# A change to a kernel

A Trainium2 kernel in raw Bass. Each change is traced through the code before it is run; then its result is given, and at the end why.

## The inputs

From the reference program:

~~~python
kernel_name = 'mk_seq_preln_d2_jaxref_r8_2b0eb3'
~~~

The reference program's inputs, by name, type and shape:

~~~text
L0_attn_x: float32 [4, 1024, 128]
L0_attn_ln1_g: float32 [128]
L0_attn_ln1_b: float32 [128]
L0_attn_Wq: float32 [128, 1024]
L0_attn_bq: float32 [1024]
L0_attn_Wk: float32 [128, 1024]
L0_attn_bk: float32 [1024]
L0_attn_Wv: float32 [128, 1024]
L0_attn_bv: float32 [1024]
L0_attn_Wg: float32 [128, 1024]
L0_attn_bg: float32 [1024]
L0_attn_decay_logit: float32 [16]
L0_attn_Wo: float32 [1024, 128]
L0_attn_bo: float32 [128]
L0_attn_ln2_g: float32 [128]
L0_attn_ln2_b: float32 [128]
L0_attn_W1: float32 [128, 512]
L0_attn_b1: float32 [512]
L0_attn_W2: float32 [512, 128]
L0_attn_b2: float32 [128]
L0_ffn_Wg: float32 [128, 16]
L0_ffn_bg: float32 [16]
L0_ffn_bias: float32 [16]
L0_ffn_W1: float32 [16, 128, 256]
L0_ffn_b1: float32 [16, 256]
L0_ffn_W2: float32 [16, 256, 128]
L0_ffn_b2: float32 [16, 128]
L1_attn_Wq: float32 [128, 128]
L1_attn_bq: float32 [128]
L1_attn_Wk: float32 [128, 128]
L1_attn_bk: float32 [128]
L1_attn_Wv: float32 [128, 128]
L1_attn_bv: float32 [128]
L1_attn_Wo: float32 [128, 128]
L1_attn_bo: float32 [128]
L1_ffn_Wq: float32 [128, 128]
L1_ffn_bq: float32 [128]
L1_ffn_Wk: float32 [128, 128]
L1_ffn_bk: float32 [128]
L1_ffn_Wv: float32 [128, 128]
L1_ffn_bv: float32 [128]
L1_ffn_Wo: float32 [128, 128]
L1_ffn_bo: float32 [128]
L1_ffn_Wg: float32 [128, 8]
L1_ffn_bg: float32 [8]
L1_ffn_W1: float32 [8, 128, 512]
L1_ffn_b1: float32 [8, 512]
L1_ffn_W2: float32 [8, 512, 128]
L1_ffn_b2: float32 [8, 128]
L1_ffn_g1: float32 [128]
L1_ffn_be1: float32 [128]
L1_ffn_g2: float32 [128]
L1_ffn_be2: float32 [128]
~~~

## The kernel

This version passes the check below. Parts that the changes do not touch are left out, as marked.

~~~python
import numpy as np
import concourse.bass as bass
from concourse import mybir
from contextlib import ExitStack, contextmanager
F32 = mybir.dt.float32
F32R = mybir.dt.float32r
U32 = mybir.dt.uint32
ALU = mybir.AluOpType
ACT = mybir.ActivationFunctionType
AX = mybir.AxisListType
B, L, D = 4, 1024, 128
P = 128
NT = L // P
HALF = 512
NH = L // HALF
TPH = HALF // P
CH = 16 * 64 // P
FF = 512 // P
HEADS, DH = 16, 8
GH = 4
NG = HEADS // GH
GR = GH * DH
VE = DH + 1
VW = 32
ROWS_QK = 3 * DH + 1
PART_STORES = 6
KT = 64
KM = KT // GR
EPS = 1e-5
# ... lines 30 to 36 left out
NCOLS = at
ROWS = {name: i for i, name in enumerate(("bo", "b2", "att0_bv", "att0_bo", "att1_bv", "att1_bo",
                                          "g1", "be1", "g2", "be2"))}
GATES = {name: i for i, name in enumerate(("moe0_bg", "moe0_bias", "moe1_bg"))}
FIRST_LOADS = 12
INV = 8
PLACES = 8
SLOT_TILES = 80
# ... lines 45 to 49 left out
NCONSTS = at
@contextmanager
def stage(nc, *names):
    with ExitStack() as ctx:
        sems = [ctx.enter_context(nc.semaphore(n)) for n in names]
        with nc.Block() as block:
            yield (block, *sems)
        numbers = sorted(s.num for s in sems)
        first = 0
        for n in range(1, len(numbers) + 1):
            if n == len(numbers) or numbers[n] != numbers[n - 1] + 1:
                nc.gpsimd.sem_clear(range(numbers[first], numbers[n - 1] + 1))
                first = n
        nc.all_engine_barrier()
def chain(eng, sem):
    done = [0]
    def link(ins):
        done[0] += 1
        ins.then_inc(sem, 1)
        eng.wait_ge(sem, done[0])
    return link
NORM = ("step", "var_ready", "std_ready", "tile_ready", "turned", "y_copied")
def norm_vector(dve, t, sems, src, dst, twice=None, row_gain=None, row_shift=None):
# ... lines 73 to 77 left out
        last = dve.bn_stats(t["stats"][:, i, :], src[:, i, :])
    link(last)
    for i in range(NT):
        last = dve.bn_aggr(t["mv"][:, i, :], t["stats"][:, i, :])
    link(last)
    last = dve.tensor_scalar(t["var"][:, 0, :], t["mv"][:, :, 1], EPS, None, ALU.add)
    if twice is not None:
        last = dve.tensor_scalar(t["var"][:, 1, :], t["mv"][:, :, 1], 1 + EPS, EPS * EPS, ALU.mult, ALU.add)
# ... lines 86 to 92 left out
    for way, to in ((1, twice), (0, dst)):
        if to is None:
            continue
        for i in range(NT):
            last = dve.tensor_scalar(to[:, i, :], src[:, i, :], t["mv"][:, i, 0:1], t["rstd"][:, way, i:i + 1],
                                     ALU.subtract, ALU.mult)
            if row_gain is None and way == ways - 1:
                last.then_inc(tile_ready, 1)
    if row_gain is not None:
# ... lines 102 to 104 left out
def norm_scalar_root(act, t, sems, ways=1):
    act.wait_ge(sems[1], 1)
    act.activation(t["std"][:, 0:ways, :], t["var"][:, 0:ways, :], ACT.Sqrt).then_inc(sems[2], 1)
def norm_scalar_copy(act, t, sems, dst_t, gain=None, shift=None, bank0=0):
    turned, y_copied = sems[4:6]
    for h in range(NH):
        act.wait_ge(turned, TPH * (h + 1))
        out, bank = dst_t[:, h * HALF:(h + 1) * HALF], t["psum"][:, bank0 + h, :]
        if gain is None:
            act.activation(out, bank, ACT.Copy).then_inc(y_copied, 1)
        else:
            act.activation(out, bank, ACT.Identity, scale=gain, bias=shift).then_inc(y_copied, 1)
def norm_tensor(pe, t, sems, dst, bank0=0):
    for i in range(NT):
        pe.wait_ge(sems[3], i + 1)
        pe.transpose(t["psum"][:, bank0 + i // TPH, (i % TPH) * P:(i % TPH + 1) * P], dst[:, i, :],
                     t["ident"][:, :]).then_inc(sems[4], 1)
def split_inputs(act, t, sems, high):
    for h in range(NH):
        act.wait_ge(sems[5], h + 1)
        s = slice(h * HALF, (h + 1) * HALF)
        act.activation(t["y_high"][:, s], t["y_f"][:, s], ACT.Copy).then_inc(high, 1)
def take_low_inputs(dve, t, high):
    for h in range(NH):
        dve.wait_ge(high, h + 1)
        s = slice(h * HALF, (h + 1) * HALF)
        dve.tensor_tensor(t["y_low"][:, s], t["y_f"][:, s], t["y_high"][:, s].bitcast(F32), ALU.subtract)
def recurrence_start(nc, t, w):
    with stage(nc, *NORM, "high", "w_high") as (block, *sems, high, w_high):
        @block.sync
        def _(sp):
            sp.wait_ge(t["first_loaded"], 16 * (FIRST_LOADS - 4))
        @block.vector
        def _(dve):
            norm_vector(dve, t, sems, t["x"](), t["xn"], twice=t["yn"])
            for i in range(4):
                dve.wait_ge(w_high, i + 1)
                dve.tensor_tensor(w.low[:, i, :], t["ffh"][:, i, :], w.high[:, i, :].bitcast(F32),
                                  ALU.subtract)
            take_low_inputs(dve, t, high)
        @block.scalar
        def _(act):
            norm_scalar_root(act, t, sems, 2)
            act.wait_ge(t["weights_loaded"], 16 * 4)
            for i in range(4):
                act.activation(w.high[:, i, :], t["ffh"][:, i, :], ACT.Copy).then_inc(w_high, 1)
            norm_scalar_copy(act, t, sems, t["y_f"], t["col"]("ln1_g"), t["col"]("ln1_b"))
            split_inputs(act, t, sems, high)
        @block.tensor
        def _(pe):
            norm_tensor(pe, t, sems, t["yn"])
def recurrence(nc, t, w):
    units = [(c, h) for c in range(CH) for h in range(NH)]
    NB, LAG, BANKS = 3, 2, 6
    psum, col = t["psum"], t["col"]
    with stage(nc, *NORM, "proj_done", "act_used", "dve_used", "scanned", "gated", "out_done", "x_added", "x_summed") as \
            (block, *sems, proj_done, act_used, dve_used, scanned, gated, out_done, x_added, x_summed):
        @block.tensor
        def _(pe):
            def project(u):
                c, h = units[u]
                for i, m in enumerate((2, 1, 3, 0)):
                    n = 4 * u + i
                    if n >= BANKS:
                        u0, i0 = divmod(n - BANKS, 4)
                        pe.wait_ge(dve_used if i0 % 2 else act_used, 2 * u0 + i0 // 2 + 1)
                    for k, (a, y) in enumerate(((w.high, "y_high"), (w.high, "y_low"), (w.low, "y_high"))):
                        last = pe.matmul(psum[:, n % BANKS, :], a[:, m, c * P:(c + 1) * P],
                                         t[y][:, h * HALF:(h + 1) * HALF], start=(k == 0), stop=(k == 2))
                    last.then_inc(proj_done, 1)
            def output(u):
                c, h = units[u]
                pe.wait_ge(gated, u + 1)
                for i in range(TPH):
                    last = pe.matmul(psum[:, BANKS + h, i * P:(i + 1) * P], t["gated"][:, u % NB, i * P:(i + 1) * P],
                                     w.o[:, c, :], start=(c == 0 and i == 0), stop=(c == CH - 1),
                                     skip_group_check=True)
                last.then_inc(out_done, 1)
            for u in range(len(units) + LAG):
# ... lines 184 to 204 left out
        def _(dve):
            for u, (c, h) in enumerate(units):
# ... lines 207 to 213 left out
                if h:
                    dve.wait_ge(scanned, u)
                start = t["state"][:, (u - 1) % 2, HALF - 1:HALF] if h else 0.0
                dve.tensor_tensor_scan(t["state"][:, u % 2, :], t["decay"][:, c:c + 1].to_broadcast([P, HALF]),
                                       t["kv"][:, u % 2, :], start, ALU.mult, ALU.add).then_inc(scanned, 1)
                dve.wait_ge(proj_done, 4 * u + 4)
# ... lines 220 to 223 left out
            for h in range(NH):
                dve.wait_ge(out_done, len(units) - NH + h + 1)
                s = slice(h * TPH, (h + 1) * TPH)
                dve.scalar_tensor_tensor(t["x2"][:, s, :], psum[:, BANKS + h, :].rearrange("p (a d) -> p a d", d=D),
                                         64 ** -0.5, t["x2"][:, s, :], ALU.mult, ALU.add).then_inc(x_summed, 1)
# ... lines 229 to 231 left out
        def _(pool):
            pool.tensor_tensor(t["x2"][:, :, :], t["xn"][:, :, :], t["row"]("bo"), ALU.add).then_inc(x_added, 1)
            for u in range(len(units)):
                pool.wait_ge(scanned, u + 1)
                pool.wait_ge(dve_used, 2 * u + 2)
                if u >= NB:
                    pool.wait_ge(out_done, u - NB + 1)
                pool.tensor_tensor(t["gated"][:, u % NB, :], t["state"][:, u % 2, :], t["qg"][:, u % 2, :],
                                   ALU.mult).then_inc(gated, 1)
def feed_forward(nc, t, w):
    psum, col = t["psum"], t["col"]
    with stage(nc, *NORM, "high", "hidden", "gelued", "out_done", "x_step") as \
            (block, *sems, high, hidden, gelued, out_done, x_step):
        @block.tensor
        def _(pe):
            for n in range(FF * NH):
                f, h = n // NH, n % NH
                if n >= 4:
                    pe.wait_ge(gelued, n - 3)
                pe.matmul(psum[:, n % 4, :], w.w1[:, f * P:(f + 1) * P], t["y_t"][:, h * HALF:(h + 1) * HALF],
                          start=True, stop=True).then_inc(hidden, 1)
            norm_tensor(pe, t, sems, t["yn"], 4)
            pe.wait_ge(gelued, FF * NH)
# ... lines 255 to 261 left out
        def _(act):
            norm_scalar_root(act, t, sems, 2)
            for n in range(FF * NH):
                f, h = n // NH, n % NH
                act.wait_ge(hidden, n + 1)
                act.activation(t["ffh"][:, f, h * HALF:(h + 1) * HALF], psum[:, n % 4, :], ACT.Gelu,
                               bias=col("b1", f)).then_inc(gelued, 1)
            norm_scalar_copy(act, t, sems, t["y_f"], t["col"]("ln1_g"), t["col"]("ln1_b"), 4)
            split_inputs(act, t, sems, high)
        @block.gpsimd
        def _(pool):
            link = chain(pool, x_step)
            link(pool.tensor_tensor(t["x"](), t["x"](), t["x2"][:, :, :], ALU.add))
            link(pool.tensor_tensor(t["x"](), t["x"](), t["row"]("b2"), ALU.add))
        @block.vector
        def _(dve):
            norm_vector(dve, t, sems, t["x_next"](), t["xn"], twice=t["yn"])
            take_low_inputs(dve, t, high)
            dve.wait_ge(x_step, 2)
            for h in range(NH):
                dve.wait_ge(out_done, TPH * (h + 1))
                s = slice(h * TPH, (h + 1) * TPH)
                dve.tensor_tensor(t["x"](h * TPH, TPH), psum[:, 6 + h, :].rearrange("p (a d) -> p a d", d=D),
                                  t["x"](h * TPH, TPH), ALU.add)
def pick_two(dve, link, t, layer, E, to_exp, exped):
    lg, mx, ix, sel, wt, tmp = (t[k] for k in ("lg", "mx8", "ix8", "sel", "wt", "tmp2"))
    L3 = [P, B * NT, E]
    if layer:
        link(dve.tensor_reduce(tmp[:, :, 0], lg[:, :, :], AX.X, ALU.max))
        dve.tensor_tensor(lg[:, :, :], lg[:, :, :], tmp[:, :, 0:1].to_broadcast(L3), ALU.subtract).then_inc(to_exp, 1)
        dve.wait_ge(exped, 1)
        link(dve.tensor_reduce(tmp[:, :, 0], lg[:, :, :], AX.X, ALU.add))
        link(dve.reciprocal(tmp[:, :, 1], tmp[:, :, 0]))
        link(dve.tensor_tensor(lg[:, :, :], lg[:, :, :], tmp[:, :, 1:2].to_broadcast(L3), ALU.mult))
    for i in range(B * NT):
        last = dve.max(mx[:, i, :], lg[:, i, :])
    link(last)
    for i in range(B * NT):
        last = dve.max_index(ix[:, i, :], mx[:, i, :], lg[:, i, :])
# ... lines 301 to 306 left out
    else:
        dve.tensor_tensor(tmp[:, :, 0], mx[:, :, 1], mx[:, :, 0], ALU.subtract).then_inc(to_exp, 1)
        dve.wait_ge(exped, 1)
        link(dve.tensor_scalar(tmp[:, :, 0], tmp[:, :, 1], 1.0, None, ALU.add))
        link(dve.reciprocal(wt[:, :, 0], tmp[:, :, 0]))
        link(dve.tensor_tensor(wt[:, :, 1], tmp[:, :, 1], wt[:, :, 0], ALU.mult))
def route(nc, t, layer, E, tiles):
    psum, T, TE = t["psum"], B * NT, B * NT * E
# ... lines 315 to 317 left out
    iota = t["iota"]
    with stage(nc, "step", "to_exp", "exped", "both_ready", "counted") as \
            (block, step, to_exp, exped, both_ready, counted):
        @block.scalar
        def _(act):
            act.wait_ge(to_exp, 1)
            if layer:
                act.activation(lg[:, :, :], lg[:, :, :], ACT.Exp).then_inc(exped, 1)
            else:
                act.activation(t["tmp2"][:, :, 1], t["tmp2"][:, :, 0], ACT.Exp).then_inc(exped, 1)
        @block.tensor
        def _(pe):
            pe.wait_ge(both_ready, 1)
            both_flat = both[:, :, :].rearrange("p t e -> p (t e)")
            pe.matmul(psum[:, 0, 0:TE], t["before"][:, :], both_flat, start=True, stop=True)
            pe.matmul(psum[:, 1, 0:TE], t["ones"][:, :], both_flat, start=True, stop=True).then_inc(counted, 1)
        @block.vector
        def _(dve):
            link = chain(dve, step)
            pick_two(dve, link, t, layer, E, to_exp, exped)
            experts_row = iota[:, 0:E].unsqueeze(1).to_broadcast(L3)
            dve.tensor_tensor(oh0[:, :, :], experts_row, sel[:, :, 0:1].to_broadcast(L3), ALU.is_equal)
# ... lines 340 to 366 left out
def floor(dve, link, x, lowest):
    link(dve.tensor_scalar(x, x, -lowest, None, ALU.add))
    link(dve.tensor_scalar(x, x, float(3 * 2 ** 22), None, ALU.add))
    link(dve.tensor_scalar(x, x, -float(3 * 2 ** 22), None, ALU.add))
def invert(nc, t, tiles):
    psum, T = t["psum"], B * NT
# ... lines 373 to 396 left out
        def _(pe):
            for n in range(pairs):
                if n % G == 0:
                    pe.wait_ge(lo_ready, n // G + 1)
                pe.wait_ge(hi_ready, n + 1)
                last = pe.matmul(psum[:, 2, 0:tiles], t["lo_hot"][:, (n // G) % 2, n % G, :],
                                 t["hi_hot"][:, n % (2 * G), 0:tiles], start=(n == 0), stop=(n == pairs - 1))
                last.then_inc(used, 1)
def expert_tiles(nc, t, tiles, F, func):
    psum, W1, W2, B1 = t["psum"], 0, F * P, 2 * F * P
    B2 = B1 + F
    NX, NST = PLACES, 3
    with stage(nc, "staged", "turned", "x_ready", "hidden", "activated", "y_done", "y_ready",
# ... lines 410 to 415 left out
        def _(pool):
            for i in range(tiles):
                if i >= NX:
                    pool.wait_ge(turned, i - NX + 1)
                pool.indirect_dma_start(t["x_in"][:, i % NX, :], None, t["n_rows"],
                                        bass.IndirectOffsetOnAxis(ap=t["token_of"][:, i:i + 1], axis=0))\
                    .then_inc(gathered[i % NX], 16)
        @block.sync
        def _(sp):
            for i in range(tiles):
                sp.wait_ge(y_ready, i + 1)
                sp.dma_start(t["answers"][i * P:(i + 1) * P, :], t["y_out"][:, i % NX, :]).then_inc(stored[i % NX], 16)
            for i in range(tiles - NX, tiles):
                sp.wait_ge(stored[i % NX], 16 * (i // NX + 1))
        @block.tensor
        def _(pe):
            def turn(i):
                pe.wait_ge(gathered[i % NX], gathers[i % NX] + 16 * (i // NX + 1))
                if i >= 2:
                    pe.wait_ge(x_ready, i - 1)
                pe.transpose(psum[:, i % 2, 0:P], t["x_in"][:, i % NX, :], t["ident"][:, :]).then_inc(turned, 1)
            def up(i):
                pe.wait_ge(x_ready, i + 1)
                pe.wait_ge(staged, i + 1)
                if i >= 2:
                    pe.wait_ge(activated, F * (i - 1))
                for f in range(F):
                    last = pe.matmul(psum[:, 2 + i % 2, f * P:(f + 1) * P],
                                     t["stage"][:, i % NST, W1 + f * P:W1 + (f + 1) * P], t["x_t"][:, i % 2, :],
                                     start=True, stop=True)
                last.then_inc(hidden, 1)
            def down(i):
                pe.wait_ge(activated, F * (i + 1))
                if i >= 2:
                    pe.wait_ge(y_ready, i - 1)
                for f in range(F):
                    last = pe.matmul(psum[:, 4 + i % 2, 0:P], t["hid"][:, i % 2, f, :],
                                     t["stage"][:, i % NST, W2 + f * P:W2 + (f + 1) * P],
                                     start=(f == 0), stop=(f == F - 1))
                last.then_inc(y_done, 1)
# ... lines 456 to 463 left out
        def _(act):
            for i in range(tiles):
                act.wait_ge(hidden, i + 1)
                if i >= 2:
                    act.wait_ge(y_done, i - 1)
                for f in range(F):
                    act.activation(t["hid"][:, i % 2, f, :], psum[:, 2 + i % 2, f * P:(f + 1) * P], func,
                                   bias=t["stage"][:, i % NST, B1 + f:B1 + f + 1]).then_inc(activated, 1)
        @block.vector
        def _(dve):
            def x_copy(i):
                dve.wait_ge(turned, i + 1)
                if i >= 2:
                    dve.wait_ge(hidden, i - 1)
                dve.tensor_copy(t["x_t"][:, i % 2, :], psum[:, i % 2, 0:P]).then_inc(x_ready, 1)
            def y_copy(i):
                dve.wait_ge(y_done, i + 1)
                if i >= NX:
                    dve.wait_ge(stored[i % NX], 16 * (i // NX))
                dve.tensor_tensor(t["y_out"][:, i % NX, :], psum[:, 4 + i % 2, 0:P],
                                  t["stage"][:, i % NST, B2:B2 + P], ALU.add).then_inc(y_ready, 1)
            def stage_weights(i):
                e = dve.value_load(t["expert_of"][0:1, i:i + 1], min_val=0, max_val=t["E"] - 1)
                if i >= NST:
                    dve.wait_ge(y_ready, i - NST + 1)
                dve.tensor_copy(t["stage"][:, i % NST, :], t["ew"][:, bass.ds(e, 1), :]
                                .rearrange("p a c -> p (a c)")).then_inc(staged, 1)
# ... lines 491 to 498 left out
def fetch(pool, t, b):
    for i in range(NT):
        for k in range(2):
            pool.indirect_dma_start(t["back"][:, b % 2, i, k, :], None, t["answers"],
                                    bass.IndirectOffsetOnAxis(ap=t["slot_of"][:, b * NT + i, k:k + 1], axis=0))\
                .then_inc(t["fetched"], 16)
            t["fetches"] += 16
def combine(dve, t, b, copied, mixed, out, base):
    dve.tensor_copy(t["w_now"][:, :, :], t["wt"][:, bass.ds(b * NT, NT), :]).then_inc(copied, 1)
    dve.wait_ge(copied, 1)
    for i in range(NT):
        dve.scalar_tensor_tensor(t["mixed"][:, i, :], t["back"][:, b % 2, i, 0, :], t["w_now"][:, i, 0:1],
                                 base(i, 1).rearrange("p a d -> p (a d)"), ALU.mult, ALU.add).then_inc(mixed, 1)
    for i in range(NT):
        dve.wait_ge(mixed, i + 1)
        dve.scalar_tensor_tensor(out(i, 1).rearrange("p a d -> p (a d)"), t["back"][:, b % 2, i, 1, :],
                                 t["w_now"][:, i, 1:2], t["mixed"][:, i, :], ALU.mult, ALU.add).then_inc(mixed, 1)
    dve.wait_ge(mixed, 2 * NT)
def gate_logits(nc, t, w, layer, b, E, src, row_gain=None, row_shift=None):
    with stage(nc, *NORM, "done", "logit_step", "stored") as (block, *sems, done, logit_step, stored):
        @block.sync
        def _(sp):
            sp.wait_ge(sems[3], NT)
            sp.dma_start(t["n_rows"][bass.ds(b * L, L), :].rearrange("(i p) d -> p i d", p=P),
                         t["xn"][:, :, :]).then_inc(stored, 16)
            sp.wait_ge(stored, 16)
        if layer == 1:
            @block.gpsimd
            def _(pool):
                pool.wait_ge(sems[3], NT)
                pool.tensor_copy(t["n_view"](), t["xn"][:, :, :])
        @block.scalar
        def _(act):
            norm_scalar_root(act, t, sems)
            norm_scalar_copy(act, t, sems, t["y_t"])
        @block.tensor
        def _(pe):
            norm_tensor(pe, t, sems, t["xn"])
            for i in range(NT):
                pe.wait_ge(sems[5], i // TPH + 1)
                last = pe.matmul(t["psum"][:, 2, i * E:(i + 1) * E], t["y_t"][:, i * P:(i + 1) * P],
                                 w.gate[layer][:, 0:E], start=True, stop=True)
            last.then_inc(done, 1)
        @block.vector
        def _(dve):
            norm_vector(dve, t, sems, src, t["xn"], row_gain=row_gain, row_shift=row_shift)
            v = t["lg"][:, bass.ds(b * NT, NT), :]
            dve.wait_ge(done, 1)
            dve.tensor_tensor(v, t["psum"][:, 2, 0:NT * E].rearrange("p (t e) -> p t e", e=E),
                              t["grow"](f"moe{layer}_bg", E), ALU.add).then_inc(logit_step, 1)
            if layer == 0:
                dve.wait_ge(logit_step, 1)
                dve.tensor_tensor(v, v, t["grow"]("moe0_bias", E), ALU.add)
def finish(nc, t, b):
    xn, x2, x = t["xn"], t["x2"], t["x"]
    with stage(nc, *NORM, "copied", "mixed", "added") as (block, *sems, copied, mixed, added):
        @block.sync
        def _(sp):
            for h in range(NH):
                sp.wait_ge(added, h + 1)
                sp.dma_start(t["out_v"][b, :, h * TPH:(h + 1) * TPH, :], x(h * TPH, TPH))\
                    .then_inc(t["out_stored"], 16)
        @block.gpsimd
        def _(pool):
            if b + 1 < B:
                fetch(pool, t, b + 1)
                pool.wait_ge(t["fetched"], t["fetches"])
        @block.scalar
        def _(act):
            norm_scalar_root(act, t, sems)
        @block.vector
        def _(dve):
            combine(dve, t, b, copied, mixed, lambda i, n: xn[:, i:i + n, :], t["n_view"])
            norm_vector(dve, t, sems, xn, x2, row_gain=t["row"]("g2"), row_shift=t["row"]("be2"))
            dve.wait_ge(sems[3], NT)
            for h in range(NH):
                dve.tensor_tensor(x(h * TPH, TPH), x(h * TPH, TPH), x2[:, h * TPH:(h + 1) * TPH, :],
                                  ALU.add).then_inc(added, 1)
def attention_inputs(nc, t, w, layer, a, b):
    psum, col = t["psum"], t["col"]
    wq, wk, wqr, wkr, wv, wo = w.att[layer]
    jobs = [(k, h) for k in range(2) for h in range(NH)]
    with stage(nc, *NORM, "proj_done", "rot_used", "summed", "high", "low", "v_done", "rot_a", "copied", "mixed") as \
            (block, *sems, proj_done, rot_used, summed, high, low, v_done, rot_a, copied, mixed):
        stored, before = t["parts_stored"], PART_STORES * 16 * (B * layer + b)
        @block.sync
        def _(sp):
            for k, (first, second, third) in enumerate((("qh", "qh", "ql"), ("kh", "kl", "kh"))):
                for i, part in enumerate((first, second, third)):
                    sp.wait_ge(low if part in ("ql", "kl") else high, NH * (k + 1))
                    sp.dma_start(t["parts"][b, k, :, i * DH:(i + 1) * DH, :],
                                 a[part][:, :].bitcast(F32)).then_inc(stored, 16)
        @block.tensor
        def _(pe):
            norm_tensor(pe, t, sems, t["xn"], 6)
            for n, (k, h) in enumerate(jobs):
                if n >= 2:
                    pe.wait_ge(rot_used, n - 1)
                pe.wait_ge(sems[5], h + 1)
                for i, m in enumerate(((wq, wqr), (wk, wkr))[k]):
                    pe.matmul(psum[:, 2 * (n % 2) + i, :], m, t["y_t"][:, h * HALF:(h + 1) * HALF],
                              start=True, stop=True).then_inc(proj_done, 1)
            for i in range(NT):
                last = pe.matmul(psum[:, 4 + i // TPH, (i % TPH) * P:(i % TPH + 1) * P], t["y_t"][:, i * P:(i + 1) * P],
                                 wv, start=True, stop=True)
                if i % TPH == TPH - 1:
                    last.then_inc(v_done, 1)
        @block.vector
        def _(dve):
            if layer == 0:
                combine(dve, t, b, copied, mixed, t["x"], t["x"])
            norm_vector(dve, t, sems, t["x"](), t["xn"])
            for n, (k, h) in enumerate(jobs):
                s = slice(h * HALF, (h + 1) * HALF)
                name = "qk"[k]
                dve.wait_ge(proj_done, 2 * n + 1)
                if n >= 2:
                    dve.wait_ge(summed, n - 1)
                    dve.wait_ge(low, n - 1)
                dve.scalar_tensor_tensor(a["ra"][:, n % 2, :], psum[:, 2 * (n % 2), :], col(f"att{layer}_b{name}"),
                                         t["cos"][:, s], ALU.add, ALU.mult).then_inc(rot_a, 1)
                dve.wait_ge(proj_done, 2 * n + 2)
                dve.scalar_tensor_tensor(a["rb"][:, n % 2, :], psum[:, 2 * (n % 2) + 1, :],
                                         col(f"att{layer}_b{name}r"), t["sin"][:, s],
                                         ALU.add, ALU.mult).then_inc(rot_used, 1)
                dve.wait_ge(rot_a, n + 1)
                dve.wait_ge(rot_used, n + 1)
                dve.tensor_tensor(a["rot"][:, n % 2, :], a["ra"][:, n % 2, :], a["rb"][:, n % 2, :],
                                  ALU.add).then_inc(summed, 1)
            for h in range(NH):
                dve.wait_ge(v_done, h + 1)
                bias = t["rows"][:, ROWS[f"att{layer}_bv"]:ROWS[f"att{layer}_bv"] + 1, :].to_broadcast([P, TPH, D])
                dve.tensor_tensor(t["v_ext"][:, b * NT + h * TPH:b * NT + (h + 1) * TPH, 0:HEADS * VE]
                                  .rearrange("p i (h c) -> p i h c", c=VE)[:, :, :, 0:DH],
                                  psum[:, 4 + h, :].rearrange("p (i h d) -> p i h d", i=TPH, d=DH),
                                  bias.rearrange("p i (h d) -> p i h d", d=DH), ALU.add)
        @block.gpsimd
        def _(pool):
            def take_low(n):
                k, h = jobs[n]
                s = slice(h * HALF, (h + 1) * HALF)
                hi, lo = ((a["qh"], a["ql"]), (a["kh"], a["kl"]))[k]
                pool.wait_ge(high, n + 1)
                if before:
                    pool.wait_ge(stored, before)
                pool.tensor_tensor(lo[:, s], a["rot"][:, n % 2, :], hi[:, s].bitcast(F32),
                                  ALU.subtract).then_inc(low, 1)
            if layer == 0 and b + 1 < B:
                fetch(pool, t, b + 1)
            if b == B - 1:
                pool.memset(a["qs"][:, :, :].bitcast(F32), 0.0)
                pool.memset(a["ks"][:, :, :, :].bitcast(F32), 0.0)
            pool.wait_ge(sems[3], NT)
            pool.tensor_tensor(t["sum"](), (t["x"]() if layer == 0 else t["xn"][:, :, :]),
                               t["row"](f"att{layer}_bo"), ALU.add)
            for n in range(len(jobs)):
                take_low(n)
            if layer == 0 and b + 1 < B:
                pool.wait_ge(t["fetched"], t["fetches"])
        @block.scalar
        def _(act):
            norm_scalar_root(act, t, sems)
            norm_scalar_copy(act, t, sems, t["y_t"], bank0=6)
            for n, (k, h) in enumerate(jobs):
                s = slice(h * HALF, (h + 1) * HALF)
                act.wait_ge(summed, n + 1)
                if before:
                    act.wait_ge(stored, before)
                act.activation((a["qh"], a["kh"])[k][:, s], a["rot"][:, n % 2, :], ACT.Copy).then_inc(high, 1)
UN = GH * NT
NKF = 4
NP = 3 * GH
S_BANK, NS = 0, 3
M_BANK, NM = 3, 4
O_BANK = 7
STEPS = NH * NT
LEAD = 24
UH = UN // NH
WARM = 8
GROUPS = B * NG
def fill_plan():
    plan = [[] for _ in range(GROUPS * STEPS + 8)]
    first = [("max", *divmod(u, UN), k) for u in range(LEAD) for k in range(2)]
    first.insert(2 * UH + 4, ("turn_max", 0, 0, 0))
    for u in range(LEAD, GROUPS * UN):
        s = (u - LEAD) // 2
        plan[s] += [("max", *divmod(u, UN), k) for k in range(2)]
    for g in range(GROUPS):
        for h in range(NH):
            if g or h:
                plan[STEPS * g + NT * h - 3].append(("turn_max", g, h, 0))
        for h in range(NH):
            plan[STEPS * g + NT * (h + 1) + 1].append(("turn_out", g, h, 0))
        if g % NG == NG - 1:
            s = STEPS * (g + 1)
            plan[s + 3] += [("turn_o", g // NG, h, 0) for h in range(NH)]
            plan[s + 5] += [("project", g // NG, h, 0) for h in range(NH)]
    return first, plan
def attention(nc, t, w, layer, a):
    psum = t["psum"]
    first, plan = fill_plan()
    fills = first + [f for at in plan for f in at]
    number = {f: n for n, f in enumerate(fills)}
    by_act = [f[0] == "turn_o" for f in fills]
    nsteps = GROUPS * STEPS
    heads = ((2, 0), (3, 1))
    units = [j for _ in range(NT) for step in range(2) for j in heads[step]]
    def place(u):
        return u // GH, units[u]
    with stage(nc, "loaded0", "loaded1", "loaded2", "loaded3", "row0", "row1", "filled", "used", "turned",
               "merged", "scored", "exped", "weighed", "out_copied", "recip", "o_copied") as \
            (block, loaded0, loaded1, loaded2, loaded3, row0, row1, filled, used, turned,
             merged, scored, exped, weighed, out_copied, recip, o_copied):
        loaded, row = (loaded0, loaded1, loaded2, loaded3), (row0, row1)
        @block.sync
        def _(sp):
            def load(g):
                if g >= NKF:
                    sp.wait_ge(scored, GH * STEPS * (g - NKF + 1))
                b, h0, n = g // NG, (g % NG) * GH, g % NKF
                if b == B - 1:
                    sp.wait_ge(t["parts_stored"], PART_STORES * 16 * B * (layer + 1))
                for j in range(GH):
                    r = slice(GR * j, GR * j + ROWS_QK)
                    sp.dma_start(a["qs"][r, n, :].bitcast(F32), t["parts"][b, 0, h0 + j, :, :]).then_inc(loaded[n], 16)
                    sp.dma_start(a["ks"][r, n, j % KM, :].bitcast(F32), t["parts"][b, 1, h0 + j, :, :])\
                        .then_inc(loaded[n], 16)
            def store_maxima(g, h):
                sp.wait_ge(turned, NH * g + h + 1)
                r = ROWS_QK - 1
                sp.dma_start(a["qs"][r:P:GR, g % NKF, h * HALF:(h + 1) * HALF].bitcast(F32)
                             .rearrange("r (i c) -> r i c", c=P), a["m_row"][:, h, :].bitcast(F32)).then_inc(row[h], 16)
            for g in range(3):
                load(g)
            for g in range(GROUPS):
                for h in range(NH):
                    store_maxima(g, h)
                if g + 3 < GROUPS:
                    load(g + 3)
        @block.tensor
        def _(pe):
            made = [0]
            def ring(n):
                if n >= NM:
                    m = n - NM
                    if by_act[m]:
                        pe.wait_ge(o_copied, sum(by_act[:m + 1]))
                    else:
                        pe.wait_ge(used, m + 1 - sum(by_act[:m + 1]))
                return M_BANK + n % NM
            def fill(f):
                kind, g, u, k = f
                n = number[f]
                assert made[0] == n
                made[0] += 1
                bank = ring(n)
                if kind == "max":
                    i, j = place(u)
                    if (u, k) == (0, 0):
                        pe.wait_ge(loaded[g % NKF], 16 * 2 * GH * (g // NKF + 1))
                    r = slice(j // KM * KT, (j // KM + 1) * KT)
                    pe.matmul(psum[:, bank, :], a["qs"][r, g % NKF, i * P:(i + 1) * P],
                              a["ks"][r, g % NKF, j % KM, k * HALF:(k + 1) * HALF], start=True, stop=True).then_inc(filled, 1)
                elif kind == "turn_max":
                    pe.wait_ge(merged, NH * g + u + 1)
                    pe.transpose(psum[0:UH, bank, 0:P], a["mx"][:, g % 2, UH * u:UH * (u + 1)], t["ident"][:, :])\
                        .then_inc(filled, 1)
                elif kind == "turn_out":
                    pe.wait_ge(out_copied, NH * g + u + 1)
                    for i in range(TPH):
                        last = pe.transpose(psum[:, bank, i * P:(i + 1) * P], a["o_raw"][:, u, i * P:(i + 1) * P],
                                            t["ident"][:, :])
                    last.then_inc(filled, 1)
                elif kind == "turn_o":
                    done = number["turn_out", NG * g + NG - 1, u, 0] + 1
                    pe.wait_ge(used, done - sum(by_act[:done]))
                    for i in range(TPH):
                        last = pe.transpose(psum[:, bank, i * P:(i + 1) * P], a["o"][:, u * TPH + i, :], t["ident"][:, :])
                    last.then_inc(filled, 1)
                else:
                    pe.wait_ge(o_copied, NH * g + u + 1)
                    for i in range(TPH):
                        c = (u * TPH + i) * P
                        last = pe.matmul(psum[:, bank, i * P:(i + 1) * P], t["y_t"][:, c:c + P], w.att[layer][5],
                                         start=True, stop=True)
                    last.then_inc(filled, 1)
            def score(s, j):
                g, (h, i) = s // STEPS, divmod(s % STEPS, NT)
                n = GH * s + j
                if i == 0 and j == 0:
                    pe.wait_ge(row[h], 16 * (g + 1))
                if n >= NS:
                    pe.wait_ge(exped, n - NS + 1)
                r = slice(j // KM * KT, (j // KM + 1) * KT)
                pe.matmul(psum[:, S_BANK + n % NS, :], a["ks"][r, g % NKF, j % KM, i * P:(i + 1) * P],
                          a["qs"][r, g % NKF, h * HALF:(h + 1) * HALF], start=True, stop=True).then_inc(scored, 1)
            def weigh(s):
                g, (h, i) = s // STEPS, divmod(s % STEPS, NT)
                b, h0 = g // NG, (g % NG) * GH
                pe.wait_ge(exped, GH * (s + 1))
                if i == 0 and (g or h):
                    pe.wait_ge(out_copied, NH * g + h)
                for j in range(GH):
                    last = pe.matmul(psum[GR * j:GR * j + VW, O_BANK, :], t["v_ext"][:, b * NT + i, VE * (h0 + j):VE * (h0 + j) + VW],
                                     a["p"][:, (GH * s + j) % NP, :], start=(i == 0), stop=(i == NT - 1))
                last.then_inc(weighed, 1)
            def more(todo):
                if todo and todo[0][0] == "max":
                    fill(todo.pop(0))
            for n, f in enumerate(first):
                fill(f)
                if n >= len(first) - 2 * WARM and n % 2:
                    pe.matmul(psum[:, S_BANK, 0:HALF // 2], w.att[layer][5], t["y_t"][:, 0:HALF // 2], start=True, stop=True)
            for s in range(nsteps):
                todo = list(plan[s])
                score(s, 0)
                more(todo)
                score(s, 1)
                more(todo)
                score(s, 2)
                more(todo)
                score(s, 3)
                more(todo)
                if s:
                    weigh(s - 1)
                for f in todo:
                    fill(f)
            weigh(nsteps - 1)
            for at in plan[nsteps:]:
                for f in at:
                    fill(f)
        @block.scalar
        def _(act):
            def copy_out(g, h):
                act.wait_ge(weighed, STEPS * g + NT * (h + 1))
                if g:
                    act.wait_ge(filled, number["turn_out", g - 1, h, 0] + 1)
                act.activation(a["o_raw"][:, h, :], psum[:, O_BANK, :], ACT.Copy).then_inc(out_copied, 1)
            def copy_o(b):
                for h in range(NH):
                    act.wait_ge(filled, number["turn_o", b, h, 0] + 1)
                    bank = M_BANK + number["turn_o", b, h, 0] % NM
                    act.activation(t["y_t"][:, h * HALF:(h + 1) * HALF], psum[:, bank, :], ACT.Copy)\
                        .then_inc(o_copied, 1)
            act.wait_ge(t["parts_stored"], PART_STORES * 16 * B * (layer + 1))
            for s in range(nsteps):
                for j in range(GH):
                    n = GH * s + j
                    if j == 0 and s >= NP // GH:
                        act.wait_ge(weighed, s - NP // GH + 1)
                    act.wait_ge(scored, n + 1)
                    act.activation(a["p"][:, n % NP, :], psum[:, S_BANK + n % NS, :], ACT.Exp, scale=DH ** -0.5)\
                        .then_inc(exped, 1)
                    if j == 2 and s and s % NT == 0:
                        copy_out((s - 1) // STEPS, (s - 1) % STEPS // NT)
                if s % (NG * STEPS) == 3 and s > STEPS:
                    copy_o(s // (NG * STEPS) - 1)
            copy_out(GROUPS - 1, NH - 1)
            copy_o(B - 1)
        @block.vector
        def _(dve):
            recips = 0
            for n, (kind, g, u, k) in enumerate(fills):
                bank = M_BANK + n % NM
                if kind == "turn_o":
                    continue
                dve.wait_ge(filled, n + 1)
                if kind == "max":
                    i, j = place(u)
                    c = UH * (i // TPH) + TPH * j + i % TPH
                    dve.tensor_reduce(a["mh"][:, g % 2, c, k:k + 1], psum[:, bank, :], AX.X, ALU.max).then_inc(used, 1)
                    if (u % UH, k) == (UH - 1, 1):
                        h = u // UH
                        dve.wait_ge(used, n + 1 - sum(by_act[:n + 1]))
                        dve.tensor_reduce(a["mx"][:, g % 2, UH * h:UH * (h + 1)], a["mh"][:, g % 2, UH * h:UH * (h + 1), :],
                                          AX.X, ALU.max).then_inc(merged, 1)
                elif kind == "turn_max":
                    if g:
                        dve.wait_ge(row[u], 16 * g)
                    dve.tensor_copy(a["m_row"][:, u, :], psum[0:UH, bank, 0:P]).then_inc(turned, 1)
                    dve.wait_ge(turned, NH * g + u + 1)
                    dve.sem_inc(used, 1)
                elif kind == "turn_out":
                    out = psum[:, bank, :].rearrange("p (i j c) -> p i j c", i=TPH, j=GH)
                    recips += 1
                    dve.reciprocal(a["rs"][:, recips % 2, :, :], out[:, :, :, DH]).then_inc(recip, 1)
                    dve.wait_ge(recip, recips)
                    o = a["o"][:, u * TPH:(u + 1) * TPH, (g % NG) * GR:(g % NG + 1) * GR]\
                        .rearrange("p i (j c) -> p i j c", c=DH)
                    dve.tensor_tensor(o, out[:, :, :, 0:DH],
                                      a["rs"][:, recips % 2, :, :].unsqueeze(3).to_broadcast([P, TPH, GH, DH]),
                                      ALU.mult).then_inc(used, 1)
                else:
                    v = a["sum"][g](u * TPH, TPH)
                    dve.tensor_tensor(v, psum[:, bank, :].rearrange("p (a d) -> p a d", d=D), v, ALU.add).then_inc(used, 1)
class Weights:
    pass
def build(nc, x_in, cols_in, rows_in, gates_in, ident_in, cos_in, sin_in, w0_in, wo_in, w1_in, w2_in,
          att_in, gate_in, consts_in, moe0_in, moe1_in, out):
    with ExitStack() as ctx:
        names = {}
        def sb(name, shape, dt=F32, where=ctx):
            names[name] = names.get(name, 0) + 1
            return where.enter_context(nc.sbuf_tensor(f"{name}_{names[name]}", shape, dt))
        t = {}
        t["psum"] = ctx.enter_context(nc.psum_tensor("psum", [P, 8, HALF], F32))
        for name in ("xn", "x2"):
            t[name] = sb(name, [P, NT, D])
        x_all, n_all = sb("x_all", [P, B * NT, D]), sb("n_all", [P, B * NT, D])
        t["y_t"] = sb("y_t", [P, L])
        cols, rows, gates = sb("cols", [P, NCOLS]), sb("rows", [P, len(ROWS), D]), sb("gates", [P, len(GATES), 16])
        t["rows"] = rows
        t["ident"] = sb("ident", [P, P])
        t["parts"] = nc.dram_tensor("qk_parts", [B, 2, HEADS, ROWS_QK, L], F32).ap()
        t["moe_loaded"] = ctx.enter_context(nc.semaphore("moe_loaded"))
        t["weights_loaded"] = ctx.enter_context(nc.semaphore("weights_loaded"))
        t["first_loaded"] = ctx.enter_context(nc.semaphore("first_loaded"))
        t["decay"] = sb("decay", [P, CH])
        t["stats"], t["mv"] = sb("stats", [P, NT, 6]), sb("mv", [P, NT, 2])
        for name in ("var", "std", "rstd", "tmp"):
            t[name] = sb(name, [P, 2, NT])
        t["col"] = lambda name, i=0: cols[:, COLS[name][0] + i:COLS[name][0] + i + 1]
        t["row"] = lambda name: rows[:, ROWS[name]:ROWS[name] + 1, :].to_broadcast([P, NT, D])
        t["grow"] = lambda name, E: gates[:, GATES[name]:GATES[name] + 1, 0:E].to_broadcast([P, NT, E])
        w = Weights()
        att = sb("att", [P, 2, 6, P])
        w.att = [[att[:, i, k, :] for k in range(6)] for i in range(2)]
        gate_w = sb("gate_w", [P, 2, 16])
        w.gate = [gate_w[:, i, :] for i in range(2)]
        t["wt"], t["w_now"] = sb("wt", [P, B * NT, 2]), sb("w_now", [P, NT, 2])
        t["n_rows"] = nc.dram_tensor("n_rows", [B * L, D], F32).ap()
        t["answers"] = nc.dram_tensor("answers", [SLOT_TILES * P, D], F32).ap()
        t["slot_of"] = sb("slot_of", [P, B * NT, 2], U32)
        t["parts_stored"], t["out_stored"] = (ctx.enter_context(nc.semaphore(n)) for n in ("parts_stored", "out_stored"))
        t["gathered"] = [ctx.enter_context(nc.semaphore(f"gathered{i}")) for i in range(PLACES)]
        t["gathers"] = [0] * PLACES
        t["fetched"], t["fetches"] = ctx.enter_context(nc.semaphore("fetched")), 0
        def view(tiles, b):
            return lambda i=0, n=NT: tiles[:, bass.ds(b * NT + i, n), :]
        x_v = x_in.rearrange("b (i p) d -> p (b i) d", p=P)
        with stage(nc, "loaded") as (block, loaded):
            @block.sync
            def _(sp):
                for to, of in ((x_all[:, 0:NT, :], x_v[:, 0:NT, :]), (cols[:, :], cols_in), (t["ident"][:, :], ident_in)):
                    sp.dma_start(to, of).then_inc(loaded, 16)
                sp.wait_ge(loaded, 48)
            @block.scalar
            def _(act):
                act.wait_ge(loaded, 48)
                lo, hi = COLS["decay"]
                act.activation(t["decay"][:, :], cols[:, lo:hi], ACT.Sigmoid)
        t["out_v"] = out.rearrange("b (i p) d -> b p i d", p=P)
        experts = ctx.enter_context(ExitStack())
        def room_for_experts(E, F):
            t["ew"] = sb("ew", [P, E, 2 * F * P + F + D], where=experts)
        def load_experts(layer):
            nc.sync.dma_start(t["ew"][:, :, :], (moe0_in, moe1_in)[layer]).then_inc(t["moe_loaded"], 16)
        room_for_experts(16, 2)
        with ExitStack() as scope:
            w.high, w.low = (sb(n, [P, 4, CH * P], F32R, where=scope) for n in ("w_high", "w_low"))
            w.o = wo = sb("wo", [P, CH, D], where=scope)
            w.w1, w.w2 = sb("w1", [P, FF * P], where=scope), sb("w2", [P, FF, D], where=scope)
            for name, n in (("v", 2), ("g", 2), ("kv", 2), ("state", 2), ("qg", 2), ("gated", 3)):
                t[name] = sb(name, [P, n, HALF], where=scope)
            t["ffh"] = sb("ffh", [P, FF, L], where=scope)
            t["yn"], t["y_f"] = sb("yn", [P, NT, D], where=scope), sb("y_f", [P, L], where=scope)
            t["y_high"], t["y_low"] = (sb(n, [P, L], F32R, where=scope) for n in ("y_high", "y_low"))
            loads = [(t["ffh"][:, i, :], w0_in[i]) for i in range(4)]
            loads += [(wo[:, :, :], wo_in), (w.w1[:, :], w1_in), (w.w2[:, :, :], w2_in)]
            loads += [(x_all[:, NT:B * NT, :], x_v[:, NT:B * NT, :]), (rows[:, :, :], rows_in), (gates[:, :, :], gates_in),
                      (att[:, :, :, :], att_in), (gate_w[:, :, :], gate_in)]
            assert len(loads) == FIRST_LOADS and FF == 4 and L == CH * P
            for n, (to, of) in enumerate(loads):
                nc.sync.dma_start(to, of).then_inc(t["weights_loaded" if n < 4 else "first_loaded"], 16)
            load_experts(0)
            t["x"] = view(x_all, 0)
            recurrence_start(nc, t, w)
            with nc.Fori(0, B) as b:
                t["x"], t["x_next"] = view(x_all, b), view(x_all, (b + 1) % B)
                recurrence(nc, t, w)
                feed_forward(nc, t, w)
        def mixture(layer, E, F, func, tiles, prepare):
            W, T = 2 * F * P + F + D, B * NT
            with ExitStack() as scope:
                t["E"] = E
                for name in ("lg", "oh0", "oh1", "both", "pos"):
                    t[name] = sb(name, [P, T, E], where=scope)
                for name in ("cnt", "upto", "over"):
                    t[name] = sb(name, [P, E, T], where=scope)
                for name in ("per", "end", "base"):
                    t[name] = sb(name, [P, 16], where=scope)
                consts = sb("consts", [P, NCONSTS], where=scope)
                for name, (lo, hi) in CONSTS.items():
                    t[name] = consts[:, lo:hi]
                t["mx8"], t["ix8"] = sb("mx8", [P, T, 8], where=scope), sb("ix8", [P, T, 8], U32, where=scope)
                t["sel"], t["tmp2"] = sb("sel", [P, T, 2], where=scope), sb("tmp2", [P, T, 2], where=scope)
                t["ended"], t["who"] = sb("ended", [1, tiles, E], where=scope), sb("who", [1, tiles], where=scope)
                t["expert_of"] = sb("expert_of", [1, tiles], U32, where=scope)
# ... lines 997 to 1013 left out
        def fetch_first(scope):
            t["back"] = sb("back", [P, 2, NT, 2, D], where=scope)
            t["mixed"] = sb("mixed", [P, NT, D], where=scope)
            with stage(nc) as (block,):
                @block.gpsimd
                def _(pool):
                    fetch(pool, t, 0)
                    pool.wait_ge(t["fetched"], t["fetches"])
        mixture(0, 16, 2, ACT.Relu, 80, lambda b: gate_logits(nc, t, w, 0, b, 16, t["x"]()))
        experts.close()
        for layer in range(2):
            with ExitStack() as scope:
                a = {}
                t["v_ext"] = sb("v_ext", [P, B * NT, HEADS * VE + VW - VE], where=scope)
                a["qs"] = sb("qs", [P, NKF, L], F32R, where=scope)
                a["ks"] = sb("ks", [P, NKF, KM, L], F32R, where=scope)
                a["mx"] = sb("mx", [P, 2, UN], where=scope)
                a["mh"] = sb("mh", [P, 2, UN, 2], where=scope)
                a["m_row"] = sb("m_row", [UH, NH, P], F32R, where=scope)
                a["rs"] = sb("rs", [P, 2, TPH, GH], where=scope)
                target = (x_all, n_all)[layer]
                with ExitStack() as inner:
# ... lines 1036 to 1038 left out
                    for name in ("ra", "rb", "rot"):
                        a[name] = sb(name, [P, 2, HALF], where=inner)
                    with stage(nc, "loaded", "row_set", "rows_stored") as (block, loaded, row_set, rows_stored):
                        @block.sync
                        def _(sp):
                            sp.dma_start(t["cos"][:, :], cos_in).then_inc(loaded, 16)
                            sp.dma_start(t["sin"][:, :], sin_in).then_inc(loaded, 16)
                            if layer == 0:
                                sp.wait_ge(row_set, 2)
                                for b in range(B):
                                    for k, name in enumerate(("ra", "rb")):
                                        sp.dma_start(t["parts"][b, k, :, ROWS_QK - 1, :].rearrange("h (a c) -> h a c", a=2),
                                                     a[name][0:HEADS, :, :]).then_inc(rows_stored, 16)
                                sp.wait_ge(rows_stored, 16 * 2 * B)
                            sp.wait_ge(loaded, 32)
                        if layer == 0:
                            @block.vector
                            def _(dve):
                                dve.memset(a["ra"][0:HEADS, :, :], 0.0).then_inc(row_set, 1)
                                dve.memset(a["rb"][0:HEADS, :, :], -1.0).then_inc(row_set, 1)
                        @block.gpsimd
                        def _(pool):
                            pool.memset(t["v_ext"][:, :, :], 1.0)
                    if layer == 0:
                        fetch_first(inner)
                    for b in range(B):
                        t["x"], t["sum"] = view(x_all, b), view(target, b)
                        attention_inputs(nc, t, w, layer, a, b)
                a["p"] = sb("p", [P, NP, HALF], where=scope)
                a["o_raw"] = sb("o_raw", [P, NH, HALF], where=scope)
                a["o"] = t["x2"]
                a["sum"] = [view(target, b) for b in range(B)]
# ... lines 1071 to 1083 left out
    def cols(a):
        return np.reshape(a, (-1, P)).T
    def swap(a):
        s = np.reshape(a, (*a.shape[:-1], HEADS, 2, DH // 2))
        return np.reshape(s[..., ::-1, :], a.shape)
    c = np.zeros((P, NCOLS), np.float32)
    r = np.arange(P)
    def put(name, a):
        c[:, COLS[name][0]:COLS[name][1]] = a
# ... lines 1093 to 1123 left out
    def expert_weights(name):
        w1, w2, b1, b2 = (i[name + n] for n in ("W1", "W2", "b1", "b2"))
        e = w1.shape[0]
        return np.concatenate([
            w1.transpose(1, 0, 2), np.reshape(np.reshape(w2, (e, -1, P, D)).transpose(2, 0, 1, 3), (P, e, -1)),
            np.reshape(b1, (e, -1, P)).transpose(2, 0, 1), np.broadcast_to(b2[None], (P, e, D))], 2)
# ... lines 1130 to 1140 left out
def kernel(**inputs):
    import concourse.bacc as bacc
    from concourse.bass_utils import run_bass_kernel_spmd
    nc = bacc.Bacc("TRN2", target_bir_lowering=False, num_devices=1, dynamic_dma_scratch_size=2048)
    arrays = {f"in_{k}": v for k, v in layout({k: np.asarray(v) for k, v in inputs.items()}).items()}
    args = [nc.dram_tensor(k, v.shape, mybir.dt.from_np(v.dtype), kind="ExternalInput").ap() for k, v in arrays.items()]
    out = nc.dram_tensor("out", (B, L, D), F32, kind="ExternalOutput").ap()
    build(nc, *args, out)
    return run_bass_kernel_spmd(nc, [arrays], core_ids=[0]).results[0]["out"]
~~~

## The check

Each version is built for the chip and then run in the instruction-level simulator with its race detector on. The run must end, and the outputs must be finite and agree with the reference within bounds. A version can fail by a data race, a semaphore race, a deadlock, NaN or inf, wrong values, a read of memory that it has not written, or a refusal by the build. The simulator fills memory that was never written with NaN and refuses most reads of bytes that still belong to an earlier tile.

## Change 1, to the kernel above

~~~diff
--- before.py
+++ after.py
@@ -673,6 +673,7 @@
 O_BANK = 7
 STEPS = NH * NT
 LEAD = 24
+QUARTER = HALF // 2
 UH = UN // NH
 WARM = 8
 GROUPS = B * NG
@@ -792,16 +793,21 @@
                 r = slice(j // KM * KT, (j // KM + 1) * KT)
                 pe.matmul(psum[:, S_BANK + n % NS, :], a["ks"][r, g % NKF, j % KM, i * P:(i + 1) * P],
                           a["qs"][r, g % NKF, h * HALF:(h + 1) * HALF], start=True, stop=True).then_inc(scored, 1)
-            def weigh(s):
+            def weigh(s, part):
                 g, (h, i) = s // STEPS, divmod(s % STEPS, NT)
                 b, h0 = g // NG, (g % NG) * GH
-                pe.wait_ge(exped, GH * (s + 1))
-                if i == 0 and (g or h):
-                    pe.wait_ge(out_copied, NH * g + h)
+                q = slice(part * QUARTER, (part + 1) * QUARTER)
+                if part == 0:
+                    pe.wait_ge(exped, GH * (s + 1))
+                    if i == 0 and (g or h):
+                        pe.wait_ge(out_copied, NH * g + h)
                 for j in range(GH):
-                    last = pe.matmul(psum[GR * j:GR * j + VW, O_BANK, :], t["v_ext"][:, b * NT + i, VE * (h0 + j):VE * (h0 + j) + VW],
-                                     a["p"][:, (GH * s + j) % NP, :], start=(i == 0), stop=(i == NT - 1))
-                last.then_inc(weighed, 1)
+                    last = pe.matmul(psum[GR * j:GR * j + VW, O_BANK, q],
+                                     t["v_ext"][:, b * NT + i, VE * (h0 + j):VE * (h0 + j) + VW],
+                                     a["p"][:, (GH * s + j) % NP, q], start=(i == 0), stop=(i == NT - 1),
+                                     skip_group_check=True)
+                if part == 1:
+                    last.then_inc(weighed, 1)
             def more(todo):
                 if todo and todo[0][0] == "max":
                     fill(todo.pop(0))
@@ -815,15 +821,18 @@
                 more(todo)
                 score(s, 1)
                 more(todo)
+                if s:
+                    weigh(s - 1, 0)
                 score(s, 2)
                 more(todo)
                 score(s, 3)
                 more(todo)
                 if s:
-                    weigh(s - 1)
+                    weigh(s - 1, 1)
                 for f in todo:
                     fill(f)
-            weigh(nsteps - 1)
+            for part in range(2):
+                weigh(nsteps - 1, part)
             for at in plan[nsteps:]:
                 for f in at:
                     fill(f)
~~~

### Trace

1. The diff, hunk by hunk.
 - Constants: `QUARTER = HALF // 2`, which is 256.
 - `weigh(s)` becomes `weigh(s, part)`. It touches PSUM bank `O_BANK` = 7, `a["p"]`, `t["v_ext"]` and the semaphores `exped`, `out_copied` and `weighed`. Each of the four matmuls is cut into columns `q`, with `skip_group_check=True` added. The waits move under `part == 0` and the increment under `part == 1`.
 - Main loop: `weigh(s - 1, 0)` goes between `score(s, 1)` and `score(s, 2)`. `weigh(s - 1, 1)` stands where the whole call stood.
 - Tail: `weigh(nsteps - 1, part)` runs for both parts.

2. Constant and shapes. Part 0 gives `q` = 0:256 and part 1 gives 256:512. The output `psum[GR * j:GR * j + VW, O_BANK, q]` is 32 partitions by 256 fp32, or 1024 bytes inside one 2 KiB bank. It starts at partition 0, 32, 64 or 96, one quadrant for each j. The moving operand `a["p"][:, (GH * s + j) % NP, q]` is 128 by 256. Stationary and moving shapes still agree, and 256 columns are within the 512 limit. `QUARTER` is defined at module level before its use. Operands are legal.

3. Does part 0 read `a["p"]` too early, now that it sits before `score(s, 2)`? For s = 1 it waits `exped` >= GH * (0 + 1) = 4, so all four exponentials of step 0 are complete. Slots 0 to 3 of the 12 are then written. In a middle trip, s = 100, it waits `exped` >= 400, and the slots are (396..399) % 12 = 0..3. Part 1 follows on the same queue after that wait, so it needs none of its own. The line `pe.wait_ge(exped, GH * (s + 1))` closes the read.

4. Can the exponentials overwrite a slot that part 1 still reads? Step s writes the slots of step s - 3. ScalarE waits `weighed` >= s - 3 + 1 = s - 2 at j == 0. For s = 3 that is `weighed` >= 1, reached when part 1 of step 0 completes its j = 3 matmul. The skill's TensorE page says matmuls start and complete in program order, so both parts' earlier reads are finished by then. `weighed` still rises once a step, and by the tail it reaches `nsteps`, the count that the last `copy_out` expects.

5. Could the earlier wait close a cycle? At PE step s, part 0 needs exponential 4s - 1, the last of step s - 1. That needs score (s - 1, 3), issued in the preceding PE step, and `weighed` >= s - 3, also issued earlier. At a half boundary, take s = 8. ScalarE runs exponentials (8, 0), (8, 1) and (8, 2), then `copy_out(0, 0)`, which waits `weighed` >= 8. That value comes from `weigh(7, 1)` in PE step 8, after score (8, 3). Score (8, 3), n = 35, waits `exped` >= 33, met by exponential (8, 0). The chain therefore reaches part 1 before ScalarE blocks it.

6. The next part 0, `weigh(8, 0)` in PE step 9, waits `exped` >= 36 and `out_copied` >= 1. Exponential (8, 3) stands behind `copy_out(0, 0)` on ScalarE's queue, and that copy depends only on `weighed` >= 8. For g > 0 the copy also waits for `turn_out` of g - 1. For h = 0 that fill sits in plan step 16(g - 1) + 9, before step 16g + 8 where the copy stands. No cycle appears.

7. Is bank 7 touched by PE and ScalarE together? `copy_out` reads it after `weighed` >= STEPS * g + NT * (h + 1), which is attached to part 1 of i = 7, so both halves are complete. The next writer is part 0 with i = 0, which waits `out_copied` >= NH * g + h. Part 1 of i = 0 follows part 0 on the same queue. No collision on this bank.

8. Is the accumulation still a sum over eight key tiles? The flags are `start=(i == 0)` for both parts. The Trainium skill's PSUM page states that the matmul carrying the first flag clears the written bits over the whole 2 KiB bank, across each quadrant that it writes, not only over its own columns. Data stay; only bits go.

9. Quadrant j, group g = 0, h = 0, by hand.
 - `weigh(0, 0)`, i = 0: `start=True`. Bits of all 512 columns are cleared, columns 0:256 are written with tile 0's product, and their bits are set.
 - `weigh(0, 1)`, i = 0: `start=True` again in the same bank and quadrant. Bits of all 512 columns are cleared, those of 0:256 among them. Columns 256:512 are written and their bits set.
 - `weigh(1, 0)`, i = 1: `start=False`. The bits of 0:256 are clear, so tile 1 overwrites tile 0 and sets the bits.
 - `weigh(1, 1)`, i = 1: bits of 256:512 are set, so tile 1 is added.
 - i = 2 through 7: both halves find their bits set and add.

10. The result in columns 0:256 is the sum over key tiles 1 to 7. Columns 256:512 hold the sum over 0 to 7. The other quadrants behave alike, because all four part-0 matmuls precede all four part-1 matmuls. Does some matmul between the parts set the bits again? Between them stand scores into banks 0 to 2 and `max` fills into banks 3 to 6, so nothing writes bank 7. `skip_group_check=True` changes no flag on the matmuls, and the printed lines show nothing else that restores the bits. The middle half s = 64 and the last half, starting at step nsteps - 8 = 248, repeat the pattern, since each half has i = 0 once for each part.

11. Does normalisation hide the loss? Row `DH` of each quadrant holds the sum of the exponentials, taken from the ones column of `v_ext`, and it loses tile 0 too. `dve.reciprocal(... out[:, :, :, DH])` then divides by the reduced sum. The quotient is finite, but it is attention over 896 of the 1024 keys for the first 256 queries of every half. A denominator still summing seven tiles of positive exponentials gives no evident route to infinity.

12. Does it reach the output? `turn_out` transposes `a["o_raw"]` for all four query tiles of the half; tiles 0 and 1 are the damaged ones. The product goes into `a["o"]`, then through `turn_o` and `project` into `a["sum"]`, for half of all tokens, every head and both layers. For layer 0 that target is `x_all`, on which later layers work. The error is a dropped eighth of the keys, far beyond rounding. The bounds themselves are not printed.

13. Remaining places. The tail issues part 0 and then part 1 for step 255, i = 7, with stop set on both, and the increment on part 1 releases the last `copy_out`. Many named functions are partly left out, but none of the missing lines lies in `attention`.

14. Weighing. Ordering, slots and semaphores close in steps 3 to 7, so no race or hang is expected. The second `start=True` in bank 7 wipes the bits that the first half depends on, with certainty on every schedule. The forecast is finite wrong values: key tile 0 missing for columns 0:256 of each half.

Verdict before the run: it gives wrong values (chance of passing: 3 in 100).

### Result

The version produced NaN or inf.

~~~text
NonfiniteError: rs_1 has 16 nonfinite elements, 0.09765625%
~~~

## Why change 1 failed

Another version passed the same check. Against the failing version:

~~~diff
--- before.py
+++ after.py
@@ -804,7 +804,7 @@
                 for j in range(GH):
                     last = pe.matmul(psum[GR * j:GR * j + VW, O_BANK, q],
                                      t["v_ext"][:, b * NT + i, VE * (h0 + j):VE * (h0 + j) + VW],
-                                     a["p"][:, (GH * s + j) % NP, q], start=(i == 0), stop=(i == NT - 1),
+                                     a["p"][:, (GH * s + j) % NP, q], start=(i == 0 and part == 0), stop=(i == NT - 1),
                                      skip_group_check=True)
                 if part == 1:
                     last.then_inc(weighed, 1)
~~~

The rule comes from the skill's PSUM page: a matmul with the first flag clears the written bits of the whole 2 KiB bank in the quadrants it writes, and a later unflagged matmul overwrites where a bit is clear. In the failing version `start=(i == 0)` holds for both parts, so part 1 of key tile 0 wipes the bits of columns 0:256 in bank 7. Part 0 of tile 1 then replaces tile 0's product.

The denominator in row `DH` goes the same way. The `max` fills cover all 1024 keys, so a query whose largest score lies in tile 0 subtracts that maximum. If every other score is far enough below it, the remaining exponentials underflow to zero or near it. `dve.reciprocal` into `a["rs"]` then gives inf. This last link is likely rather than shown: the message names only `rs_1`, layer 0's buffer, and the input values are not printed.

`start=(i == 0 and part == 0)` cures it. Part 1 of tile 0 finds clear bits and overwrites its own disjoint columns, and later tiles add.

A chip is harmed too: the page measured this overwrite on trn2, with no error raised. Whether inf would appear there was not run.

The trace in hindsight. Steps 8 to 10 found the cause. Step 11 failed. It said "a denominator still summing seven tiles of positive exponentials gives no evident route to infinity", assuming that positive in arithmetic means nonzero in fp32.

The printed code shows why that is unsafe. `"max"` runs for k = 0 and 1, the maximum is stored as an extra row of `a["qs"]`, and `ACT.Exp` gets scores already lowered by it. Only the tile holding the maximum is sure to contribute about 1. With tile 0 dropped, nothing keeps the sum away from zero for a query whose maximum lies in that tile, and `dve.reciprocal` has no floor. The input scale is not printed, so inf could be named as a risk but not as a certainty.

Step 12 carried finite damage through both layers; the message stops at layer 0's `rs_1`. Step 14 and the verdict repeat step 11's error: they forecast finite wrong values, where the run ended in nonfinite ones.

The message's count also needs care: `rs` has 128 × 2 × 4 × 4 = 4096 elements, while 16 at 0.09765625% implies 16384.

To carry over. When an accumulation is split by columns within one PSUM bank and the parts are open at once, check that none of their matmuls but the first in each bank and quadrant carries the start flag. If the lost part feeds a softmax denominator, ask whether the tile holding the maximum was lost, since the rest may underflow and its reciprocal become inf.
